# A change to a kernel

A Trainium2 kernel in raw Bass. Each change is traced through the code before it is run; then its result is given, and at the end why.

## The inputs

From the reference program:

~~~python
kernel_name = 'mk_decoder_postln_d4_seqx_r8_9e5bbc'
~~~

The reference program's inputs, by name, type and shape:

~~~text
x: float32 [4, 256, 256]
ctx_2048: float32 [4, 256, 256]
itok_BxS_13_99985: int32 [4, 256]
L0_attn_norm_scale: float32 [256]
L0_attn_split_scale: float32 [256]
L0_attn_Wq: float32 [256, 256]
L0_attn_Wk: float32 [128, 256]
L0_attn_Wv: float32 [128, 256]
L0_attn_Wo: float32 [256, 256]
L0_xattn_W_fc: float32 [256, 256]
L0_xattn_b_fc: float32 [256]
L0_xattn_W_q: float32 [256, 256]
L0_xattn_b_q: float32 [256]
L0_xattn_W_k: float32 [256, 256]
L0_xattn_b_k: float32 [256]
L0_xattn_W_v: float32 [256, 256, 1, 1]
L0_xattn_b_v: float32 [256]
L0_ffn_SU_ug: float32 [256]
L0_ffn_SU_dp: float32 [1024]
L0_ffn_Wscale_ug: float32 [2048]
L0_ffn_Wscale_dp: float32 [256]
L0_ffn_W_up: float32 [1024, 256]
L0_ffn_W_gate: float32 [1024, 256]
L0_ffn_W_down: float32 [256, 1024]
L1_attn_Wq: float32 [256, 256]
L1_attn_Wk: float32 [256, 256]
L1_attn_Wv: float32 [256, 256]
L1_attn_Wo: float32 [256, 256]
L1_xattn_Wh: float32 [2, 128, 128]
L1_xattn_wg_w: float32 [256, 256]
L1_xattn_wo_w: float32 [256, 256]
L1_xattn_gn_gamma: float32 [256]
L1_xattn_gn_beta: float32 [256]
L1_ffn_w1: float32 [1024, 256]
L1_ffn_b1: float32 [1024]
L1_ffn_w2: float32 [256, 1024]
L1_ffn_b2: float32 [256]
L2_attn_norm_w: float32 [256]
L2_attn_W_skip: float32 [256, 512]
L2_attn_W_in: float32 [256, 512]
L2_attn_conv_w: float32 [4, 1, 512]
L2_attn_conv_b: float32 [512]
L2_attn_W_delta_1: float32 [512, 128]
L2_attn_W_delta_2: float32 [128, 512]
L2_attn_b_delta_2: float32 [512]
L2_attn_W_B: float32 [512, 16]
L2_attn_W_C: float32 [512, 16]
L2_attn_A_log: float32 [512, 16]
L2_attn_W_D: float32 [512]
L2_attn_W_out: float32 [512, 256]
L2_xattn_Wq: float32 [256, 256]
L2_xattn_bq: float32 [256]
L2_xattn_Wkv: float32 [256, 512]
L2_xattn_bkv: float32 [512]
L2_xattn_Wp: float32 [256, 256]
L2_xattn_bp: float32 [256]
L2_ffn_gate_w: float32 [8, 256]
L2_ffn_w_up: float32 [704, 256]
L2_ffn_w_gate: float32 [704, 256]
L2_ffn_w_down: float32 [256, 704]
L2_ffn_up_A: float32 [8, 16, 256]
L2_ffn_up_B: float32 [8, 704, 16]
L2_ffn_gate_A: float32 [8, 16, 256]
L2_ffn_gate_B: float32 [8, 704, 16]
L2_ffn_down_A: float32 [8, 16, 704]
L2_ffn_down_B: float32 [8, 256, 16]
L3_attn_W_qkv: float32 [256, 768]
L3_attn_b_qkv: float32 [768]
L3_attn_W_out: float32 [256, 256]
L3_attn_b_out: float32 [256]
L3_ffn_gate_weight: float32 [64, 256]
L3_ffn_w_gate: float32 [64, 256, 96]
L3_ffn_w_up: float32 [64, 256, 96]
L3_ffn_w_down: float32 [64, 96, 256]
~~~

## The kernel

This version passes the check below. Parts that the changes do not touch are left out, as marked.

~~~python
from contextlib import ExitStack
import math
import numpy as np
import concourse.bass as bass
from concourse import mybir
from concourse.alu_op_type import AluOpType as ALU
ACT = mybir.ActivationFunctionType
F32 = mybir.dt.float32
BF16 = mybir.dt.bfloat16
I32 = mybir.dt.int32
AX = mybir.AxisListType
P = 128
B, S, D = 4, 256, 256
T = B * S
TILES = T // P
DC = D // P
HALF = 512
# ... lines 18 to 21 left out
STAGES = range(0, 12)
# ... lines 23 to 94 left out
        rows = lambda w: w.reshape(P, -1)
# ... lines 96 to 124 left out
class Core:
    def __init__(self, nc, ctx):
        self.nc, self.ctx = nc, ctx
# ... lines 128 to 130 left out
    def sem(self, name):
        if name not in self.sems:
            self.sems[name] = self.nc.alloc_semaphore(name)
            self.base[name] = 0
        return self.sems[name]
# ... lines 136 to 150 left out
    def sb(self, ctx, name, shape, dt=F32):
        return ctx.enter_context(self.nc.sbuf_tensor(name, shape, dt))
def attention_rings(k, ctx, label, turned=3):
# ... lines 154 to 177 left out
        def _(act):
            if before is not None:
                before[1](act)
            for g in filter(by_scalar, range(n)):
                act.wait_ge(filled, f0 + g + 1)
                evacuate(g, k.bank(g % 8), nc.scalar, True).then_inc(by_act, 1)
            if on_act is not None:
                on_act(act)
        @block.vector
        def _(dve):
            if before is not None:
                before[2](dve)
            if on_dve is not None:
                on_dve(dve)
            for g in (g for g in range(n) if not by_scalar(g)):
                dve.wait_ge(filled, f0 + g + 1)
                evacuate(g, k.bank(g % 8), nc.vector, False).then_inc(by_dve, 1)
        if on_sync is not None:
            @block.sync
            def _(sp):
                on_sync(sp)
        if on_pool is not None:
            @block.gpsimd
            def _(pool):
                on_pool(pool)
# ... lines 203 to 223 left out
def features_out(w, xT, chunks=DC):
# ... lines 225 to 230 left out
def rows_out(w, xT, width, chunks=DC):
# ... lines 232 to 244 left out
def layernorm_in(k, label, products, extras=(), times=1.0, out_scale=None, rows=None, eps=1e-5, turned_out=None,
                 follow=None):
    nc = k.nc
    residual, store = rows is None, k.store if rows is None else None
    rows = k.X if residual else rows
    XT, R, stats, mv, var, rstd = k.XT, k.R, k.stats, k.mv, k.var, k.rstd
# ... lines 251 to 262 left out
    with nc.Block(label) as block:
# ... lines 264 to 296 left out
        def _(dve):
            for i in range(TILES + 2):
                r = R[:, i % 4, :]
                if 1 <= i <= TILES:
                    dve.wait_ge(stats_done, s0 + i)
                    nc.vector.bn_aggr(mv[:, i - 1, :], stats[:, (i - 1) % 2, :]).then_inc(combined, 1)
# ... lines 303 to 318 left out
                if 1 <= i <= TILES:
                    dve.wait_ge(combined, c0 + i)
                    nc.vector.tensor_scalar(var[:, i - 1:i], mv[:, i - 1, 1:2], eps, None, ALU.add).then_inc(var_ready, 1)
                if i >= 2:
                    j = i - 2
                    dve.wait_ge(rstd_ready, r0 + j + 1)
                    nc.vector.tensor_scalar(rows[:, j, :], R[:, j % 4, :], mv[:, j, 0:1], rstd[:, j:j + 1],
                                            ALU.subtract, ALU.mult).then_inc(norm_done, 1)
                if i < TILES:
                    dve.wait_ge(sum_taken, m0 + i + 1)
                    if i >= 2:
                        dve.wait_ge(combined, c0 + i - 1)
                    nc.vector.bn_stats(stats[:, i % 2, :], r).then_inc(stats_done, 1)
        @block.gpsimd
        def _(pool):
# ... lines 334 to 345 left out
            for i in range(TILES):
                pool.wait_ge(var_ready, v0 + i + 1)
                nc.gpsimd.tensor_tensor(rstd[:, i:i + 1], var[:, i:i + 1], k.minus_half[:, :],
                                        ALU.pow).then_inc(rstd_ready, 1)
# ... lines 350 to 352 left out
        def _(act):
            def take_follow(j):
                act.wait_ge(follow_done, j + 1)
                follow_out(j, k.bank(4 + j % 4)).then_inc(follow_taken, 1)
            for i in range(TILES):
                act.wait_ge(rows_turned, t0 + i + 1)
                turned_out(i, k.bank(4 + i % 4)).then_inc(turned_taken, 1)
                if i >= 1 and follow is not None:
                    take_follow(i - 1)
            if follow is not None:
                take_follow(TILES - 1)
        if store is not None:
            @block.sync
            def _(sp):
                for i in range(TILES):
                    sp.wait_ge(norm_done, n0 + i + 1)
                    sp.dma_start(store[i], rows[:, i, :]).then_inc(k.sem("stored"), 16)
                sp.wait_ge(k.sem("stored"), 16 * TILES)
# ... lines 371 to 373 left out
def attention(k, label, units, per_row, scores, values, ends, n_act=3, n_of=4, row_banks=1,
# ... lines 375 to 379 left out
        k.sem(s) for s in names)
# ... lines 381 to 390 left out
    with nc.Block(label) as block:
# ... lines 392 to 439 left out
        def _(dve):
            def end_row(row):
# ... lines 442 to 445 left out
                ends(dve, row, row_bank(row)).then_inc(row_done, 1)
            for i in range(units + 3):
                if i < units:
# ... lines 449 to 451 left out
                    nc.vector.tensor_reduce(mx[:, i % 4, :],
                                            k.bank(i % 3).rearrange("p (h t) -> p h t", h=2)[:, :, :chunks(i) * P],
                                            AX.X, ALU.max, negate=True).then_inc(mx_ready, 1)
# ... lines 455 to 501 left out
def head_sums_divided(k, heads, hd, out, first=0, slot=None):
    nc, slot = k.nc, slot or hd + 1
    def ends(dve, row, bank):
# ... lines 505 to 518 left out
        def _(act):
            for i in range(TILES // 2):
                last = nc.scalar.activation(dst[:, i, :], src[:, i, :], ACT.Square, accum_out=k.ssq[:, i:i + 1])
            last.then_inc(k.sem("half_squared"), 1)
            act.wait_ge(k.sem("factors_ready"), k.at("factors_ready") + 1)
            for i in range(TILES // 2):
                nc.scalar.activation(dst[:, i, :], src[:, i, :], ACT.Copy, scale=k.inv[:, i:i + 1])
        @block.vector
        def _(dve):
            for i in range(TILES // 2, TILES):
                last = nc.vector.tensor_tensor_reduce(
                    out=dst[:, i, :], in0=src[:, i, :], in1=src[:, i, :], scale=1.0, scalar=0.0,
                    op0=ALU.mult, op1=ALU.add, accum_out=k.ssq[:, i:i + 1])
            k.link(dve, "dve_step", last)
            dve.wait_ge(k.sem("half_squared"), k.at("half_squared") + 1)
            finish(dve)
            nc.vector.engine_nop().then_inc(k.sem("factors_ready"), 1)
            for i in range(TILES // 2, TILES):
                nc.vector.tensor_scalar(dst[:, i, :], src[:, i, :], k.inv[:, i:i + 1], None, ALU.mult)
        @block.gpsimd
        def _(pool):
            pool.wait_ge(k.sem("power_base"), k.at("power_base") + 1)
            nc.gpsimd.tensor_tensor(k.powered[:, :], k.inv[:, :], k.powers[:, :], ALU.pow)\
                .then_inc(k.sem("power_done"), 1)
# ... lines 543 to 549 left out
def l0_attn(k, w):
    nc, heads, hd = k.nc, 4, 64
    wq, wk, wv, wo = (w(n, DC) for n in ("wq", "wk", "wv", "wo"))
    norm, split = w("norm"), w("split")
# ... lines 554 to 604 left out
        def _(dve):
            steps(dve)
# ... lines 607 to 614 left out
        def _(pe):
            for g in range(n):
                if g >= 4:
                    pe.wait_ge(gated_ready, d0 + g - 3)
                for out_, lhsT, rhs, start, stop in products(g, k.bank(2 * (g % 4)), k.bank(2 * (g % 4) + 1)):
                    last = nc.tensor.matmul(out_, lhsT, rhs, start=start, stop=stop, skip_group_check=True)
                last.then_inc(ready, 1)
        @block.scalar
        def _(act):
            for g in range(n):
                act.wait_ge(ready, g0 + g + 1)
                if g >= 4:
                    act.wait_ge(gated_ready, d0 + g - 3)
                nc.scalar.activation(k.gated[:, g % 4, :], k.bank(2 * (g % 4)), ACT.Silu,
                                     scale=gate_scale(g)).then_inc(silu_ready, 1)
        @block.vector
        def _(dve):
            if first is not None:
                first(dve)
            for g in range(n):
                dve.wait_ge(silu_ready, s0 + g + 1)
                nc.vector.scalar_tensor_tensor(out(g), k.bank(2 * (g % 4) + 1), up_scale(g), k.gated[:, g % 4, :],
                                               ALU.mult, ALU.mult).then_inc(gated_ready, 1)
                if mask is not None:
                    dve.wait_ge(gated_ready, d0 + g + 1)
                    nc.vector.tensor_tensor(out(g), out(g), mask(g), ALU.mult)
        if on_sync is not None:
            @block.sync
            def _(sp):
                on_sync(sp)
# ... lines 645 to 654 left out
def attention16(k, label, q, kk, v1, out, mask=None):
# ... lines 656 to 661 left out
        k.sem(s) for s in names)
# ... lines 663 to 668 left out
    ends = head_sums_divided(k, heads, hd, out, slot=32)
# ... lines 670 to 680 left out
    with nc.Block(f"{label}_attention") as block:
# ... lines 682 to 745 left out
        def _(dve):
            def end_row(row):
# ... lines 748 to 750 left out
                ends(dve, row, row_bank(row)).then_inc(row_done, 1)
# ... lines 752 to 831 left out
def l0_ffn(k, w):
    nc, inter = k.nc, 1024
    chunks = inter // P
    wug, wd, had = w("wug", DC), w("wd", chunks), w("had")
# ... lines 836 to 885 left out
def l1_attn(k, w):
    nc = k.nc
    wqk, wv, wo = w("wqk", DC), w("wv", DC), w("wo", DC)
    with ExitStack() as ctx:
# ... lines 890 to 916 left out
        def ends(dve, b, bank):
# ... lines 918 to 991 left out
        def _(act):
            for i in range(TILES):
                ins = nc.scalar.activation(k.squares[:, :width], src[:, i, :], ACT.Square, accum_out=k.ssq[:, i:i + 1])
                if i + 1 < TILES:
                    k.link(act, "act_step", ins)
            ins.then_inc(squared, 1)
            for i in filter(by_act, range(TILES)):
                act.wait_ge(added, d0 + i + 1)
                nc.scalar.activation(qrows[:, i, :], k.wide[:, i % 2, :width], ACT.Copy, bias=-ROUND).then_inc(taken, 1)
# ... lines 1001 to 1029 left out
        def _(pool):
            pool.wait_ge(k.sem("power_base"), k.at("power_base") + 1)
            nc.gpsimd.tensor_tensor(k.powered[:, :], k.inv[:, :], k.powers[:, :], ALU.pow)\
                .then_inc(k.sem("power_done"), 1)
# ... lines 1034 to 1039 left out
def l1_ffn(k, w):
    nc, inter = k.nc, 1024
    chunks = inter // P
    w1, w2, b1, b2 = w("w1", DC), w("w2", chunks), w("b1"), w("b2")
    with ExitStack() as ctx:
# ... lines 1045 to 1055 left out
            def _(act):
                nc.scalar.activation(sign1[:, :, :], w1, ACT.Sign)
                nc.scalar.activation(sign2[:, :, :], w2, ACT.Sign)
            @block.vector
            def _(dve):
                for n, wn in enumerate((w1, w2)):
                    nc.vector.tensor_reduce(sums[:, n:n + 1], wn, AX.XY, ALU.add, apply_absolute_value=True)
# ... lines 1063 to 1065 left out
        def turn(q, qT, n_chunks):
            def products(g, bank):
                half_bank = bank.bitcast(BF16)
                blocks = [(g * 8 + n) for n in range(8)]
# ... lines 1070 to 1126 left out
def l3_xattn(k, w):
    nc, experts, per_expert = k.nc, 4, 12500 // 4
    with ExitStack() as ctx:
        k.gated = k.sb(ctx, "l3x_gated", [P, 4, HALF])
        own, ids = k.sb(ctx, "l3x_own", [P, experts, T]), k.sb(ctx, "l3x_ids", [P, T], I32)
# ... lines 1132 to 1148 left out
        with nc.Block("l3x_up") as block:
# ... lines 1150 to 1162 left out
            def _(act):
                for g in range(units):
                    act.wait_ge(filled, g + 1)
                    if g >= 4:
                        act.wait_ge(gated_ready, g - 3)
                    nc.scalar.activation(k.gated[:, g % 4, :], k.bank(g % 8), ACT.Silu).then_inc(silu_ready, 1)
            @block.vector
            def _(dve):
                choose(dve)
                for g in range(units):
                    e, rest = divmod(g, 4)
                    m, cols = half_of(rest)
                    dve.wait_ge(silu_ready, g + 1)
                    nc.vector.tensor_tensor(h[:, e, m, cols], k.bank(g % 8), k.gated[:, g % 4, :],
                                            ALU.mult).then_inc(gated_ready, 1)
            @block.gpsimd
            def _(pool):
                pool.wait_ge(k.sem("l3x_chosen"), 1)
                for g in range(units):
                    e, rest = divmod(g, 4)
                    m, cols = half_of(rest)
                    pool.wait_ge(gated_ready, g + 1)
                    nc.gpsimd.tensor_tensor(h[:, e, m, cols], h[:, e, m, cols], own[:, e, cols],
                                            ALU.mult).then_inc(masked, 1)
            @block.sync
            def _(sp):
                sp.dma_start(ids[:, :], k.token_ids).then_inc(ids_loaded, 16)
# ... lines 1190 to 1200 left out
def l2_attn(k, w):
# ... lines 1202 to 1204 left out
    norm, conv_b, bd2, dskip, pick = (w(n) for n in ("norm", "conv_b", "bd2", "dskip", "pick"))
    with ExitStack() as ctx:
# ... lines 1207 to 1279 left out
            def _(act):
                nc.scalar.activation(a_neg[:, :, :], alog, ACT.Exp)
                k.link(act, act_step, nc.scalar.activation(tmp, tmp, ACT.Exp, scale=-1.0))
                for c in range(chunks):
                    nc.scalar.activation(tmp[:, c, :], tmp[:, c, :], ACT.Ln, bias=1.0).then_inc(log_ready, 1)
                nc.scalar.activation(a_neg[:, :, :], a_neg[:, :, :], ACT.Copy, scale=-1.0)
            @block.vector
            def _(dve):
                for c in range(chunks):
                    dve.wait_ge(log_ready, c + 1)
                    k.link(dve, "dve_step", nc.vector.scalar_tensor_tensor(delta[:, c, :], delta[:, c, :], 0.0,
                                                                           tmp[:, c, :], ALU.max, ALU.add))
                    nc.vector.tensor_tensor(dx[:, c, :], delta[:, c, :], x[:, c, :], ALU.mult)
        names = ("b_spread", "c_spread", "b_copied", "c_copied", "driven", "decay_ready", "scanned",
                 "weighed_by_dve", "weighed_by_pool", "summed", "gated")
        b_spread, c_spread, b_copied, c_copied, driven, decay_ready, scanned, by_dve, by_pool, summed, gated = (
# ... lines 1296 to 1303 left out
        with nc.Block("l2_scan") as block:
            @block.tensor
            def _(pe):
# ... lines 1307 to 1319 left out
                def sums(i, c):
# ... lines 1321 to 1327 left out
                    nc.tensor.matmul(sum_bank(c), k.identity[:, :], drive[:, (4 * i + c) % 8, :], start=n == 0,
                                     stop=n == states - 1, skip_group_check=True).then_inc(summed, 1)
# ... lines 1330 to 1344 left out
            def _(pool):
                def drives(i):
                    pool.wait_ge(b_copied, i + 1)
                    half = steps[i][0]
                    for c in range(chunks):
                        if i >= 2:
                            pool.wait_ge(summed, 4 * i - 7 + c)
# ... lines 1352 to 1362 left out
            def _(act):
# ... lines 1364 to 1373 left out
                def decays(i, c):
# ... lines 1375 to 1377 left out
                    source = delta[:, c, half * HALF:(half + 1) * HALF].rearrange("p (b t) -> p b t", b=2)
# ... lines 1379 to 1392 left out
            def _(dve):
# ... lines 1394 to 1410 left out
                def gate_half(half):
                    cols = slice(half * HALF, (half + 1) * HALF)
                    for c in range(chunks):
                        dve.wait_ge(summed, 4 * (half + 1) * states - chunks + c + 1)
# ... lines 1415 to 1433 left out
def l2_xattn(k, w):
# ... lines 1435 to 1438 left out
    with ExitStack() as ctx:
# ... lines 1440 to 1559 left out
            def _(pool):
                for g in range(16):
                    pool.wait_ge(copied_by_act, g + 1)
                    rows = (kk if g < 8 else q)[:, g % 8, :]
                    nc.gpsimd.tensor_tensor(rows, rows, bk if g < 8 else bq, ALU.add).then_inc(biased, 1)
                pool.wait_ge(v_scale, 1)
                nc.gpsimd.tensor_tensor(vT[:, :, :], vT[:, :, :], v_inv[:, :].unsqueeze(2).broadcast_to([P, DC, T]),
                                        ALU.mult).then_inc(v_scaled, 1)
# ... lines 1568 to 1616 left out
        with nc.Block("l2x_attention") as block:
# ... lines 1618 to 1653 left out
            def _(dve):
                for i in range(units + lag - 1):
# ... lines 1656 to 1675 left out
                    if i >= lag and (i - lag + 2) % heads == 0:
# ... lines 1677 to 1681 left out
                        nc.vector.tensor_tensor(
                            o[:, tile, :].rearrange("p (h d) -> p h d", h=heads),
                            k.bank(7)[:, :D].rearrange("p (h d) -> p h d", h=heads),
                            k.recip[:, :].unsqueeze(2).broadcast_to([P, heads, hd]), ALU.mult).then_inc(row_done, 1)
# ... lines 1686 to 1712 left out
            def _(sp):
                for u in range(1, units, 2):
                    sp.wait_ge(rounded, u + 1)
                    if u >= 6:
                        sp.wait_ge(added, u - 5)
                    sp.dma_start(pT_of(u), whole[:, u % 4, :], transpose=True).then_inc(turned_into[u // 2 % 3], 16)
# ... lines 1719 to 1722 left out
def l2_ffn(k, w):
    nc, experts, rank, hidden = k.nc, 8, 16, 704
# ... lines 1725 to 1727 left out
    wd, ua, ga, da = w("wd", chunks), w("ua", DC), w("ga", DC), w("da", chunks)
    ub, gb, db, iota = (w(n) for n in ("ub", "gb", "db", "iota"))
    U32 = mybir.dt.uint32
    with ExitStack() as ctx:
        logits, top = k.sb(ctx, "l2f_logits", [P, TILES, experts]), k.sb(ctx, "l2f_top", [P, TILES, 8])
        index, index_f = k.sb(ctx, "l2f_index", [P, TILES, 8], U32), k.sb(ctx, "l2f_index_f", [P, TILES, 8])
        chosen = k.sb(ctx, "l2f_chosen", [P, 2, 2, B])
        by_seq = k.sb(ctx, "l2f_by_seq", [8, S])
        mx, total = k.sb(ctx, "l2f_mx", [8, 1]), k.sb(ctx, "l2f_total", [8, 1])
        weight = k.sb(ctx, "l2f_weight", [P, 2, 2, B])
# ... lines 1738 to 1743 left out
        silu = k.sb(ctx, "l2f_silu", [P, 2, 2, HALF])
# ... lines 1745 to 1763 left out
        with nc.Block("l2f_experts") as block:
# ... lines 1765 to 1851 left out
            def _(dve):
# ... lines 1853 to 1858 left out
                nc.vector.tensor_copy(chosen[:, 0, :, :], tops[:, 0, 0:2, :])
                nc.vector.tensor_copy(chosen[:, 1, :, :], tops[:, 1, 0:2, :]).then_inc(chosen_ready, 1)
                k.link(dve, "dve_step", nc.vector.engine_nop())
                k.link(dve, "dve_step", nc.vector.tensor_copy(index_f[:, :, :], index[:, :, :]))
                for r in range(2):
                    last = nc.vector.tensor_tensor(pick[:, r, :, :].rearrange("p i (e n) -> p i e n", n=rank),
                                                   iota.unsqueeze(1).unsqueeze(3)
                                                   .broadcast_to([P, TILES, experts, rank]),
                                                   index_f[:, :, r].unsqueeze(2).unsqueeze(3)
                                                   .broadcast_to([P, TILES, experts, rank]),
# ... lines 1869 to 1871 left out
                nc.vector.tensor_reduce(mx[:, :], k.bank(6)[:8, :S], AX.X, ALU.max, negate=True).then_inc(seq_max, 1)
# ... lines 1873 to 1876 left out
                nc.vector.tensor_copy(weight[:, :, :, :].rearrange("p h r b -> p (h r b)"),
# ... lines 1878 to 1893 left out
                for i in range(units + 1):
# ... lines 1895 to 1901 left out
                    if i >= 1:
# ... lines 1903 to 1916 left out
                        nc.vector.tensor_tensor(product[:rows, 0, ring, :], k.bank(first_pair(u) + 1)[:rows, :],
                                                silu[:rows, 0, ring, :], ALU.mult).then_inc(first_gated, 1)
                        dve.wait_ge(second_silu, u + 1)
                        dve.wait_ge(gate_added, u + 1)
                        nc.vector.tensor_tensor(product[:rows, 1, ring, :], silu[:rows, 1, ring, :],
# ... lines 1922 to 1935 left out
            def _(pool):
                for u in range(units):
                    m, rows, ring = u % chunks, rows_of[u % chunks], u % 2
                    pool.wait_ge(first_weighed, u + 1)
                    pool.wait_ge(second_weighed, u + 1)
                    nc.gpsimd.tensor_tensor(mixed[:rows, m, half_cols(u)], ch[:rows, 0, ring, :],
                                            ch[:rows, 1, ring, :], ALU.add).then_inc(mixed_added, 1)
            @block.scalar
            def _(act):
# ... lines 1945 to 1961 left out
                for i in range(1, units + 1):
# ... lines 1963 to 1974 left out
                    nc.scalar.activation(silu[:rows, 0, ring, :], k.bank(first_pair(u))[:rows, :],
# ... lines 1976 to 1979 left out
                    nc.scalar.activation(silu[:rows, 1, ring, :], t_up[:rows, ring, :],
                                         ACT.Silu).then_inc(second_silu, 1)
        def out_products(i, bank):
            tile = slice(i * P, (i + 1) * P)
            return ([(bank[:, :D], mixed[:rows_of[m], m, tile], wd[:rows_of[m], m, :], m == 0, False, False)
                     for m in range(chunks)] + [(bank[:, :D], down[:, tile], db, False, True, False)])
        layernorm_in(k, "l2f_out", out_products)
    k.done_with("l2f_")
def l3_ffn(k, w):
    nc, experts, inter, chosen = k.nc, 64, 96, 8
    blocks = experts - 1 + T * chosen // P
# ... lines 1991 to 1998 stand in the diff
        kept = sb("kept", [P, TILES, experts], BF16)
        earlier_bf, ones_bf = sb("earlier_bf", [P, P], BF16), sb("ones_bf", [P, P], BF16)
        n_blocks, ends, base = sb("n_blocks", [P, experts]), sb("ends", [P, experts]), sb("base", [P, experts])
        place1 = sb("place1", [P, TILES, experts])
        places1, places = sb("places1", [P, TILES, chosen]), sb("places", [P, TILES, chosen])
        place_ids = sb("place_ids", [P, TILES, chosen], I32)
        block = sb("block", [P, TILES, chosen])
        block16, slot16 = sb("block16", [P, TILES, chosen], F16), sb("slot16", [P, TILES, chosen], F16)
# ... lines 2007 to 2023 stand in the diff
        (max_ready, exp_ready, kept_ready, ranked, expert_ready, expert_turned, digits_ready, slot_ready, by_block,
         scaled_ready, listed, ones_ready, numbers_ready, counted) = (k.sem("l3f_" + n) for n in names)
        lowest = -3.0e38
        spread = lambda t: t.unsqueeze(2).broadcast_to([P, TILES, experts])
        one_hot = lambda digit, i: (digit[:, i, :].unsqueeze(1).broadcast_to([P, P, chosen]), numbers16[:, :, :])
        with nc.Block("l3f_route") as block_:
            @block_.vector
            def _(dve):
# ... lines 2032 to 2042 left out
                step(nc.vector.tensor_scalar(n_blocks[:, :], k.bank(1)[:, :experts], 1.0 / P, 0.5 - 0.5 / P,
                                             ALU.mult, ALU.add))
                step(nc.vector.tensor_scalar(n_blocks[:, :], n_blocks[:, :], ROUND, -ROUND, ALU.add, ALU.add))
                step(nc.vector.tensor_tensor_scan(ends[:, :], k.ones[:, :experts], n_blocks[:, :], 0.0,
                                                  ALU.mult, ALU.add))
                step(nc.vector.tensor_tensor(base[:, :], ends[:, :], n_blocks[:, :], ALU.subtract))
                dve.wait_ge(ranked, 1)
                step(nc.vector.scalar_tensor_tensor(
                    place1[:, :, :], base[:, :].unsqueeze(1).broadcast_to([P, TILES, experts]), float(P),
# ... lines 2052 to 2066 left out
                for i in range(TILES):
                    nc.vector.tensor_tensor(in_block[:, i, :, :], *one_hot(block16, i), ALU.is_equal).then_inc(by_block, 1)
                    nc.vector.tensor_tensor(in_slot[:, i, :, :], *one_hot(slot16, i), ALU.is_equal).then_inc(slot_ready, 1)
                    if i == 0:
                        step(nc.vector.tensor_scalar(tmp[:, 0, :], ends[:, :], token[:, 0:1], None, ALU.is_le))
                        step(nc.vector.tensor_reduce(expert[:, :], tmp[:, 0, :], AX.X, ALU.add))
                        step(nc.vector.tensor_scalar(unused[:, :], expert[:, :], float(experts), None, ALU.is_equal))
                        nc.vector.scalar_tensor_tensor(expert[:, :], unused[:, :], past_end, expert[:, :],
                                                       ALU.mult, ALU.add).then_inc(expert_ready, 1)
                    if i == 1:
# ... lines 2077 to 2082 stand in the diff
                nc.vector.scalar_tensor_tensor(token_ids[:, :], k.bank(2)[:, :P], -1.0, unused_token[:, :],
                                               ALU.add, ALU.add)
            @block_.scalar
            def _(act):
                act.wait_ge(max_ready, 1)
                for i in range(TILES):
                    nc.scalar.activation(p[:, i, :], k.logits[:, i, :], ACT.Exp, bias=mx[:, i:i + 1]).then_inc(exp_ready, 1)
                act.wait_ge(numbers_ready, 1)
                for i in range(TILES):
                    act.wait_ge(by_block, i + 1)
                    nc.scalar.activation(in_block[:, i, :, :], in_block[:, i, :, :], ACT.Copy,
                                         scale=token1[:, i:i + 1]).then_inc(scaled_ready, 1)
            @block_.gpsimd
            def _(pool):
                nc.gpsimd.memset(ones_bf[:, :], 1.0)
                nc.gpsimd.tensor_copy(earlier_bf[:, :], earlier).then_inc(ones_ready, 1)
                nc.gpsimd.tensor_copy(numbers16[:, :, :], numbers.unsqueeze(2).broadcast_to([P, P, chosen]))
                nc.gpsimd.tensor_scalar(token1[:, :], token, 1.0, None, ALU.add).then_inc(numbers_ready, 1)
            @block_.sync
            def _(sp):
                sp.dma_start(k.moe_rows.rearrange("(i p) d -> p i d", p=P), k.X[:, :, :]).then_inc(rows_stored, 16)
            @block_.tensor
            def _(pe):
                pe.wait_ge(ones_ready, 1)
                pe.wait_ge(kept_ready, 1)
                for i in range(TILES):
                    last = nc.tensor.matmul(k.bank(1)[:, :experts], ones_bf[:, :], kept[:, i, :], start=i == 0,
# ... lines 2110 to 2113 left out
                for i in range(TILES - 1):
                    last = nc.tensor.matmul(by_tile[:, i + 1:, :], ones_bf[:, :], kept[:, i, :].unsqueeze(1)
                                     .broadcast_to([P, TILES - 1 - i, experts]), start=False, stop=i == TILES - 2,
                                     skip_group_check=True)
                last.then_inc(ranked, 1)
                for i in range(TILES):
                    pe.wait_ge(slot_ready, i + 1)
                    pe.wait_ge(scaled_ready, i + 1)
                    for n in range(chosen):
                        last = nc.tensor.matmul(k.bank(2)[:, :P], in_slot[:, i, :, n], in_block[:, i, :, n],
                                                start=i == 0 and n == 0, stop=i == TILES - 1 and n == chosen - 1,
                                                skip_group_check=True)
                    if i == 0:
                        pe.wait_ge(expert_ready, 1)
# ... lines 2128 to 2154 stand in the diff
                        sp.wait_ge(down_done, b - w_ring + 1)
                    sp.dma_start(of_expert[:, b % w_ring, :], k.experts[e]).then_inc(loaded[b % w_ring], 16)
                    if b >= w_ring:
# ... lines 2158 to 2172 stand in the diff
                    pe.wait_ge(x_copied, b + 1)
                    if b >= 2:
                        pe.wait_ge(h_done, b - 1)
                    for n in range(2):
                        for c in range(DC):
                            last = nc.tensor.matmul(k.bank(2 + b % 2)[:inter, n * P:(n + 1) * P],
                                                    wgu[:, b % w_ring, c, n * inter:(n + 1) * inter], xT[:, b % 3, c, :],
                                                    start=c == 0, stop=c == DC - 1, skip_group_check=True)
                    last.then_inc(gates_done, 1)
                def down(b):
                    pe.wait_ge(h_done, b + 1)
                    if b >= 2:
                        pe.wait_ge(y_copied, b - 1)
                    nc.tensor.matmul(k.bank(4 + b % 2)[:, :D], h[:inter, b % 2, :], wd[:inter, b % w_ring, :],
                                     start=True, stop=True, skip_group_check=True).then_inc(down_done, 1)
# ... lines 2188 to 2190 left out
                for b in range(blocks):
                    if b + 2 < blocks:
                        turn(b + 2)
                    if b + 1 < blocks:
                        gates(b + 1)
                    down(b)
            @block_.scalar
            def _(act):
                for b in range(blocks + 1):
                    if b < blocks:
                        act.wait_ge(gates_done, b + 1)
                        if b >= 2:
                            act.wait_ge(h_done, b - 1)
                        nc.scalar.activation(silu[:inter, b % 2, :], k.bank(2 + b % 2)[:inter, :P],
                                             ACT.Silu).then_inc(silu_done, 1)
                    if b:
                        n = b - 1
                        act.wait_ge(down_done, n + 1)
                        if n >= y_ring:
                            act.wait_ge(y_stored[n % y_ring], 16 * (n // y_ring))
                        nc.scalar.activation(y_out[:, n % y_ring, :], k.bank(4 + n % 2)[:, :D],
                                             ACT.Copy).then_inc(y_copied, 1)
            @block_.vector
            def _(dve):
                step = lambda ins: k.link(dve, "dve_step", ins)
                def copy_x(b):
                    dve.wait_ge(x_turned, b + 1)
                    if b >= 3:
                        dve.wait_ge(gates_done, b - 2)
                    nc.vector.tensor_copy(xT[:, b % 3, :, :].rearrange("p c t -> p (c t)"),
                                          k.bank(b % 2)[:, :D]).then_inc(x_copied, 1)
                def normalise():
                    dve.wait_ge(exp_ready, TILES)
                    step(nc.vector.tensor_tensor(p[:, :, :], p[:, :, :], kept[:, :, :], ALU.mult))
                    step(nc.vector.tensor_reduce(total[:, :], p[:, :, :], AX.X, ALU.add))
                    step(nc.vector.reciprocal(total[:, :], total[:, :]))
                    step(nc.vector.tensor_tensor(p[:, :, :], p[:, :, :], spread(total[:, :]), ALU.mult))
                def weights_by_place(i):
                    step(nc.vector.tensor_tensor(tmp[:, :, :], place1[:, i, :].unsqueeze(1)
                                                 .broadcast_to([P, chosen, experts]),
                                                 places1[:, i, :].unsqueeze(2).broadcast_to([P, chosen, experts]),
                                                 ALU.is_equal))
                    step(nc.vector.tensor_tensor(tmp[:, :, :], tmp[:, :, :], p[:, i, :].unsqueeze(1)
                                                 .broadcast_to([P, chosen, experts]), ALU.mult))
                    step(nc.vector.tensor_reduce(weight[:, i, :], tmp[:, :, :], AX.X, ALU.add))
                copy_x(0)
                copy_x(1)
                for b in range(blocks):
                    if b + 2 < blocks:
                        copy_x(b + 2)
                    dve.wait_ge(silu_done, b + 1)
                    if b >= 2:
                        dve.wait_ge(down_done, b - 1)
                    nc.vector.tensor_tensor(h[:inter, b % 2, :], silu[:inter, b % 2, :],
                                            k.bank(2 + b % 2)[:inter, P:2 * P], ALU.mult).then_inc(h_done, 1)
                    if b == 8:
# ... lines 2247 to 2283 stand in the diff
                    nc.vector.bn_stats(k.stats[:, i % 2, :], y[:, i, :]).then_inc(stats_done, 1)
                    dve.wait_ge(stats_done, i + 1)
                    nc.vector.bn_aggr(k.mv[:, i, :], k.stats[:, i % 2, :]).then_inc(combined, 1)
                    dve.wait_ge(combined, i + 1)
                    nc.vector.tensor_scalar(k.var[:, i:i + 1], k.mv[:, i, 1:2], 1e-5, None, ALU.add).then_inc(var_ready, 1)
                def norm(i):
                    dve.wait_ge(rstd_ready, i + 1)
                    nc.vector.tensor_scalar(k.X[:, i, :], y[:, i, :], k.mv[:, i, 0:1], k.rstd[:, i:i + 1],
                                            ALU.subtract, ALU.mult).then_inc(normed, 1)
                for i in range(TILES):
                    for n in range(chosen):
# ... lines 2295 to 2312 stand in the diff
    with ExitStack() as ctx:
        k = Core(nc, ctx)
        k.experts = experts
        k.moe_rows = nc.dram_tensor("moe_rows", (T, D), F32, kind="Internal").ap()
        k.moe_out = nc.dram_tensor("moe_out", ((63 + T * 8 // P) * P, D), F32, kind="Internal").ap()
        sb = lambda name, shape, dt=F32: k.sb(ctx, name, shape, dt)
        k.psum = ctx.enter_context(nc.psum_tensor("psum", [P, 8, HALF], F32))
        k.bank = lambda i: k.psum[:, i, :]
        k.X, k.XT, k.ctxT = sb("X", [P, TILES, D]), sb("XT", [P, DC, T]), sb("ctxT", [P, DC, T])
        k.consts = sb("consts", [P, consts.shape[1]])
        k.identity, k.half_heads = k.consts[:, :P], k.consts[:, P:]
# ... lines 2324 to 2329 stand in the diff
        k.token_ids = tokens
        k.identity_bf, k.ones = sb("identity_bf", [P, P], BF16), sb("ones", [P, P])
        widest = [max([packs[s].shape[1] for s in STAGES[n::2] if s in packs] + [1]) for n in range(2)]
        arena = [sb("arena0", [P, widest[0]]), sb("arena1", [P, widest[1]])]
        loaded = [k.sem("arena0_loaded"), k.sem("arena1_loaded")]
        loads = [0, 0]
        def load(eng, n):
            stage = STAGES[n]
            if stage not in packs:
# ... lines 2339 to 2343 left out
        with nc.Block("start") as block:
            @block.sync
            def _(sp):
                sp.dma_start(k.X[:, :, :], x).then_inc(first, 16)
                sp.dma_start(k.consts[:, :], consts).then_inc(first, 16)
                load(sp, 0)
                sp.dma_start(k.ctxT[:, :, :], ctxT).then_inc(later, 16)
                sp.wait_ge(first, 32)
            @block.vector
# ... lines 2353 to 2358 stand in the diff
            with nc.Block(f"weights{stage}") as block:
                @block.sync
                def _(sp):
                    if n + 1 < len(STAGES):
# ... lines 2363 to 2370 stand in the diff
                return piece if chunks is None else piece.rearrange("p (c m) -> p c m", c=chunks)
            if n + 1 < len(STAGES):
                k.next_loaded = (loaded[(n + 1) % 2], 16 * loads[(n + 1) % 2])
                k.w_next = lambda name, chunks, w=w, n=n: w(name, chunks, STAGES[n + 1], n + 1)
            k.store = out.rearrange("b (i p) d -> (b i) p d", p=P) if n + 1 == len(STAGES) else None
            SUBLAYERS[stage](k, w)
def kernel(**inputs):
    import concourse.bacc as _bacc
    from concourse.bass_utils import run_bass_kernel_spmd as _run
    nc = _bacc.Bacc("TRN2", target_bir_lowering=False, num_devices=1)
    a = {name: np.asarray(v) for name, v in inputs.items()}
    rows = lambda v: v.reshape(T, D).reshape(TILES, P, D).transpose(1, 0, 2)
    cols = lambda v: v.reshape(T, D).T.reshape(DC, P, T).transpose(1, 0, 2)
    arrays = {"in_x": rows(a["x"]), "in_ctxT": cols(a["ctx_2048"]),
              "in_consts": np.concatenate([np.eye(P, dtype=np.float32), head_constants()], 1),
              "in_tokens": np.broadcast_to(a["itok_BxS_13_99985"].reshape(1, T), (P, T))}
    gu = np.stack([a["L3_ffn_w_gate"], a["L3_ffn_w_up"]]).reshape(2, 64, DC, P, 96)
    down = np.zeros((64, P, D), np.float32)
# ... lines 2389 to 2391 left out
    for stage in STAGES:
# ... lines 2393 to 2399 left out
    decoder(nc, layouts, ins["in_x"], ins["in_ctxT"], ins["in_consts"],
            ins["in_tokens"], {stage: ins[f"in_pack{stage}"] for stage in STAGES if layouts[stage]},
# ... lines 2402 to 2404 left out
~~~

## The check

Each version is built for the chip and then run in the instruction-level simulator with its race detector on. The run must end, and the outputs must be finite and agree with the reference within bounds. A version can fail by a data race, a semaphore race, a deadlock, NaN or inf, wrong values, a read of memory that it has not written, or a refusal by the build. The simulator fills memory that was never written with NaN and refuses most reads of bytes that still belong to an earlier tile.

## Change 1, to the kernel above

~~~diff
--- before.py
+++ after.py
@@ -1991,8 +1991,10 @@
     numbers, token_past, earlier = w("numbers"), w("token"), w("earlier")
     token, past_end = token_past[:, :TILES], token_past[:, TILES:]
     F16 = mybir.dt.float16
-    x_ring, w_ring, y_ring = 8, 6, 8
+    gathers = blocks + TILES * chosen
+    rows_kept, in_flight, w_ring, y_ring, settled = 64, 8, 6, 8, 5
     with ExitStack() as ctx:
+        route = ctx.enter_context(ExitStack())
         sb = lambda name, shape, dt=F32: k.sb(ctx, "l3f_" + name, shape, dt)
         p, top, tmp = sb("p", [P, TILES, experts]), sb("top", [P, TILES, 8]), sb("tmp", [P, chosen, experts])
         mx, total = sb("mx", [P, TILES]), sb("total", [P, TILES])
@@ -2007,17 +2009,12 @@
         numbers16, token1 = sb("numbers16", [P, P, chosen], F16), sb("token1", [P, TILES])
         unused_token = sb("unused_token", [P, P])
         unused = sb("unused", [P, 1])
-        in_block = sb("in_block", [P, TILES, P, chosen], F16)
-        in_slot = sb("in_slot", [P, TILES, P, chosen], F16)
         expert, experts_row = sb("expert", [P, 1]), sb("experts_row", [1, P], I32)
         token_ids = sb("token_ids", [P, P], I32)
         weight = sb("weight", [P, TILES, chosen])
-        rows, xT = sb("rows", [P, x_ring, D]), sb("xT", [P, 3, DC, P])
-        of_expert = sb("of_expert", [P, w_ring, DC * 2 * inter + D])
-        wgu = of_expert[:, :, :DC * 2 * inter].rearrange("p n (c f) -> p n c f", c=DC)
-        wd = of_expert[:, :, DC * 2 * inter:]
-        silu, h = sb("silu", [P, 2, P]), sb("h", [P, 2, P])
-        y_out, y = sb("y_out", [P, y_ring, D]), sb("y", [P, TILES, D])
+        used = sb("used", [1, 1], I32)
+        in_block = k.sb(route, "l3f_in_block", [P, TILES, P, chosen], F16)
+        in_slot = k.sb(route, "l3f_in_slot", [P, TILES, P, chosen], F16)
         rows_stored = k.sem("l3f_rows_stored")
         names = ("max", "exp", "kept", "ranked", "expert", "expert_turned", "block_ready", "slot_ready", "by_block",
                  "scaled", "listed", "ones_ready", "numbers_ready", "counted")
@@ -2077,6 +2074,7 @@
                         dve.wait_ge(expert_turned, 1)
                         nc.vector.tensor_copy(experts_row[:, :], k.bank(3)[:1, :P])
                         nc.vector.tensor_copy(place_ids[:, :, :], places[:, :, :])
+                        nc.vector.tensor_copy(used[:, :], ends[0:1, experts - 1:experts])
                 dve.wait_ge(listed, 1)
                 step(nc.vector.tensor_scalar(unused_token[:, :], k.bank(2)[:, :P], 0.0, token1[:, 0:1],
                                              ALU.is_equal, ALU.mult))
@@ -2128,27 +2126,59 @@
                         nc.tensor.matmul(k.bank(3)[:1, :P], expert[:, :], k.identity[:, :], start=True, stop=True,
                                          is_transpose=True, skip_group_check=True).then_inc(expert_turned, 1)
                 last.then_inc(listed, 1)
-        names = ("x_turned", "x_copied", "gates_done", "silu_done", "h_done", "down_done", "y_copied", "weighed")
-        x_turned, x_copied, gates_done, silu_done, h_done, down_done, y_copied, weighed = (
+        route.close()
+        rows, xT = sb("rows", [P, rows_kept, D]), sb("xT", [P, 3, DC, P])
+        of_expert = sb("of_expert", [P, w_ring, DC * 2 * inter + D])
+        wgu = of_expert[:, :, :DC * 2 * inter].rearrange("p n (c f) -> p n c f", c=DC)
+        wd = of_expert[:, :, DC * 2 * inter:]
+        silu, h = sb("silu", [P, 2, P]), sb("h", [P, 2, P])
+        y_out, y = sb("y_out", [P, y_ring, D]), sb("y", [P, TILES, D])
+        names = ("x_turned", "x_copied", "gates_done", "silu_done", "h_done", "down_done", "y_copied", "weighed",
+                 "blocks_stored", "all_stored")
+        x_turned, x_copied, gates_done, silu_done, h_done, down_done, y_copied, weighed, blocks_stored, all_stored = (
             k.sem("l3f_" + n) for n in names)
-        gathered = [k.sem(f"l3f_gathered{n}") for n in range(x_ring)]
+        names = ("summed", "stats", "combined", "variance", "rstd", "normed")
+        summed, stats_done, combined, var_ready, rstd_ready, normed = (k.sem("l3f_out_" + n) for n in names)
+        gathered = [k.sem(f"l3f_gathered{n}") for n in range(in_flight)]
         loaded = [k.sem(f"l3f_loaded{n}") for n in range(w_ring)]
         y_stored = [k.sem(f"l3f_y_stored{n}") for n in range(y_ring)]
         with nc.Block("l3f_experts") as block_:
             @block_.gpsimd
             def _(pool):
+                def gather(g, source, ids):
+                    if g >= in_flight:
+                        pool.wait_ge(gathered[g % in_flight], 16 * (g // in_flight))
+                    if g >= rows_kept:
+                        pool.wait_ge(x_turned, g - rows_kept + 1)
+                    nc.gpsimd.indirect_dma_start(rows[:, g % rows_kept, :], None, source,
+                                                 bass.IndirectOffsetOnAxis(ids, 0)).then_inc(gathered[g % in_flight], 16)
+                def rstd(i):
+                    pool.wait_ge(var_ready, i + 1)
+                    nc.gpsimd.tensor_tensor(k.rstd[:, i:i + 1], k.var[:, i:i + 1], k.minus_half[:, :],
+                                            ALU.pow).then_inc(rstd_ready, 1)
                 pool.wait_ge(rows_stored, 16)
                 for b in range(blocks):
-                    if b >= x_ring:
-                        pool.wait_ge(x_turned, b - x_ring + 1)
-                    nc.gpsimd.indirect_dma_start(
-                        rows[:, b % x_ring, :], None, k.moe_rows,
-                        bass.IndirectOffsetOnAxis(token_ids[:, b:b + 1], 0)).then_inc(gathered[b % x_ring], 16)
+                    gather(b, k.moe_rows, token_ids[:, b:b + 1])
+                last_used = pool.value_load(used[0:1, 0:1], min_val=T * chosen // P, max_val=blocks)
+                pool.wait_ge(blocks_stored, last_used)
+                pool.sem_inc(all_stored, 1)
+                pool.wait_ge(all_stored, 1)
+                for j in range(TILES * chosen):
+                    gather(blocks + j, k.moe_out, place_ids[:, j // chosen, j % chosen:j % chosen + 1])
+                    if j >= 40 and j % 4 == 0:
+                        rstd((j - 40) // 4)
+                rstd(TILES - 2)
+                rstd(TILES - 1)
             @block_.sync
             def _(sp):
+                def stored(b):
+                    sp.wait_ge(y_stored[b % y_ring], 16 * (b // y_ring + 1))
+                    sp.sem_inc(blocks_stored, 1)
                 def store(b):
                     sp.wait_ge(y_copied, b + 1)
                     sp.dma_start(k.moe_out[b * P:(b + 1) * P, :], y_out[:, b % y_ring, :]).then_inc(y_stored[b % y_ring], 16)
+                    if b >= settled:
+                        stored(b - settled)
                 for b in range(blocks):
                     e = sp.value_load(experts_row[0:1, b:b + 1], min_val=0, max_val=experts - 1)
                     if b >= w_ring:
@@ -2158,15 +2188,21 @@
                         store(b - w_ring)
                 for b in range(blocks - w_ring, blocks):
                     store(b)
+                for b in range(blocks - settled, blocks):
+                    stored(b)
+                for i in range(TILES):
+                    sp.wait_ge(normed, i + 1)
+                    sp.dma_start(k.store[i], k.X[:, i, :]).then_inc(k.sem("stored"), 16)
+                sp.wait_ge(k.sem("stored"), 16 * TILES)
             @block_.tensor
             def _(pe):
                 def turn(b):
-                    pe.wait_ge(gathered[b % x_ring], 16 * (b // x_ring + 1))
+                    pe.wait_ge(gathered[b % in_flight], 16 * (b // in_flight + 1))
                     if b >= 2:
                         pe.wait_ge(x_copied, b - 1)
                     for c in range(DC):
                         last = nc.tensor.transpose(k.bank(b % 2)[:, c * P:(c + 1) * P],
-                                                   rows[:, b % x_ring, c * P:(c + 1) * P], k.identity[:, :])
+                                                   rows[:, b % rows_kept, c * P:(c + 1) * P], k.identity[:, :])
                     last.then_inc(x_turned, 1)
                 def gates(b):
                     pe.wait_ge(loaded[b % w_ring], 16 * (b // w_ring + 1))
@@ -2247,37 +2283,13 @@
                         normalise()
                     elif b >= 20 and b % 10 == 0 and b // 10 - 2 < TILES:
                         weights_by_place(b // 10 - 2)
-        names = ("summed", "stats", "combined", "variance", "rstd", "normed")
-        summed, stats_done, combined, var_ready, rstd_ready, normed = (k.sem("l3f_out_" + n) for n in names)
-        with nc.Block("l3f_combine") as block_:
-            @block_.gpsimd
-            def _(pool):
-                def rstd(i):
-                    pool.wait_ge(var_ready, i + 1)
-                    nc.gpsimd.tensor_tensor(k.rstd[:, i:i + 1], k.var[:, i:i + 1], k.minus_half[:, :],
-                                            ALU.pow).then_inc(rstd_ready, 1)
-                for n in range(y_ring):
-                    pool.wait_ge(y_stored[n], 16 * len(range(n, blocks, y_ring)))
-                for j in range(TILES * chosen):
-                    if j >= x_ring:
-                        pool.wait_ge(weighed, j - x_ring + 1)
-                    nc.gpsimd.indirect_dma_start(
-                        rows[:, j % x_ring, :], None, k.moe_out,
-                        bass.IndirectOffsetOnAxis(place_ids[:, j // chosen, j % chosen:j % chosen + 1], 0)
-                    ).then_inc(gathered[j % x_ring], 16)
-                    if j % chosen == chosen - 1 and j >= 2 * chosen:
-                        rstd(j // chosen - 2)
-                rstd(TILES - 2)
-                rstd(TILES - 1)
-            @block_.vector
-            def _(dve):
                 def add_row(j):
                     i, n = divmod(j, chosen)
-                    earlier_gathers = len(range(j % x_ring, blocks, x_ring))
-                    dve.wait_ge(gathered[j % x_ring], 16 * (earlier_gathers + j // x_ring + 1))
+                    g = blocks + j
+                    dve.wait_ge(gathered[g % in_flight], 16 * (g // in_flight + 1))
                     if n:
                         dve.wait_ge(weighed, j)
-                    nc.vector.scalar_tensor_tensor(y[:, i, :], rows[:, j % x_ring, :], weight[:, i, n:n + 1],
+                    nc.vector.scalar_tensor_tensor(y[:, i, :], rows[:, g % rows_kept, :], weight[:, i, n:n + 1],
                                                    (y if n else k.X)[:, i, :], ALU.mult, ALU.add).then_inc(weighed, 1)
                 def spread_of(i):
                     dve.wait_ge(weighed, chosen * (i + 1))
@@ -2295,18 +2307,11 @@
                         add_row(chosen * i + n)
                         if n == 1 and i:
                             spread_of(i - 1)
-                        if n == 2 and i >= 3:
-                            norm(i - 3)
-                norm(TILES - 3)
+                        if n in (4, 6) and i >= 6:
+                            norm(2 * i - 12 + (n - 4) // 2)
                 spread_of(TILES - 1)
-                norm(TILES - 2)
-                norm(TILES - 1)
-            @block_.sync
-            def _(sp):
-                for i in range(TILES):
-                    sp.wait_ge(normed, i + 1)
-                    sp.dma_start(k.store[i], k.X[:, i, :]).then_inc(k.sem("stored"), 16)
-                sp.wait_ge(k.sem("stored"), 16 * TILES)
+                for i in range(TILES - 4, TILES):
+                    norm(i)
 SUBLAYERS = {0: l0_attn, 1: l0_xattn, 2: l0_ffn, 3: l1_attn, 4: l1_xattn, 5: l1_ffn, 6: l2_attn, 7: l2_xattn,
              8: l2_ffn, 9: l3_attn, 10: l3_xattn, 11: l3_ffn}
 def decoder(nc, layouts, x, ctxT, consts, tokens, packs, experts, out):
@@ -2324,6 +2329,7 @@
         k.R, k.stats = sb("R", [P, 4, D]), sb("stats", [P, 2, 6])
         k.mv, k.var, k.rstd = sb("mv", [P, TILES, 2]), sb("var", [P, TILES]), sb("rstd", [P, TILES])
         k.minus_half = sb("minus_half", [P, 1])
+        k.zeros = sb("zeros", [P, D])
         k.logits = sb("logits", [P, TILES, 64])
         k.ssq, k.inv, k.powers, k.powered = (sb(n, [P, TILES]) for n in ("ssq", "inv", "powers", "powered"))
         k.mx, k.recip = sb("mx", [P, 4, 2]), sb("recip", [P, 16])
@@ -2353,6 +2359,7 @@
             def _(dve):
                 nc.vector.memset(k.minus_half[:, :], -0.5)
                 nc.vector.memset(k.ones[:, :], 1.0)
+                nc.vector.memset(k.zeros[:, :], 0.0)
                 dve.wait_ge(first, 32)
                 nc.vector.tensor_copy(k.identity_bf[:, :], k.identity[:, :])
         for n, stage in enumerate(STAGES):
@@ -2363,8 +2370,16 @@
                         load(sp, n + 1)
                     if stage in packs:
                         sp.wait_ge(loaded[n % 2], 16 * loads[n % 2])
+                    if n + 1 == len(STAGES):
+                        sp.wait_ge(k.sem("moe_out_cleared"), 16)
                     if n == 1:
                         sp.wait_ge(later, 16)
+                if n == 7:
+                    @block.scalar
+                    def _(act):
+                        nc.scalar.dma_start(k.moe_out.rearrange("(b p) d -> p b d", p=P),
+                                            k.zeros[:, :].unsqueeze(1).broadcast_to([P, 63 + T * 8 // P, D])
+                                            ).then_inc(k.sem("moe_out_cleared"), 16)
             def w(name, chunks=None, stage=stage, n=n):
                 at, width = layouts[stage][name]
                 piece = arena[n % 2][:, at:at + width]
~~~

### Trace

1. The hunks in order.
 - Constants: `x_ring` goes; `gathers`, `rows_kept = 64`, `in_flight = 8`, `settled = 5` come; a nested stack `route` is entered.
 - Route buffers: `in_block`, `in_slot` move to `route`; `used` [1,1] I32 is new; the expert buffers leave this place.
 - DVE routing: a copy into `used`.
 - After the route block: `route.close()`, expert buffers with `rows` of 64 slots, semaphores `blocks_stored`, `all_stored`; Pool gathers all 191 pieces in one block.
 - SP: `stored(b)`, final stores. PE: new semaphore and slot indices.
 - DVE: the combine work joins the expert block, with `norm` rescheduled.
 - `decoder`: `k.zeros`, its memset, a clearing DMA to `k.moe_out` at n == 7 on Activation, a wait at the last stage.

2. Sizes. T = 1024, TILES = 8, chosen = 8, so `blocks` = 63 + 64 = 127 and `gathers` = 191. `gathers` is not read in the printed lines; harmless.

3. Space. Does the larger `rows` fit? `in_block` and `in_slot` are 8·128·8·2 = 16384 bytes each, old `rows` 8192, new `rows` 65536. The peak grows by 65536 − 32768 − 8192 = 24576 bytes, plus 1024 for `zeros`, a few for `used`. The arena widths are in left-out lines, so the total cannot be formed. The printed l3f buffers, `rows` included, come to about 115 KiB, against the roughly 208 KiB the Trainium skill gives as usable. This remains a residual risk, with no overflow shown.

4. Reuse of the route area. `in_block`, `in_slot` are the last SBUF tensors allocated in the printed part before `route.close()`, so releasing them is last-in first-out. Can a late reader of them meet a write of `rows`? Their last reader is the PE group ending in `last.then_inc(listed, 1)`, and DVE passes `dve.wait_ge(listed, 1)` in the same block before writing `token_ids`. The new tensors are first touched in the next `nc.Block`; Pool's gathers need `token_ids`, already handed across that block end. Closed, with the block end as the join. The later exit of `ctx` finds `route` empty.

5. `used`. `nc.vector.tensor_copy(used[:, :], ends[0:1, experts - 1:experts])` reads the F32 inclusive scan, written under `step` well before, and converts to I32 on partition 0. A sum of 64 ceilings for 8192 places lies between 64 and 127, matching `min_val=T * chosen // P, max_val=blocks`. Pool loads it in the next block.

6. Gathers on Pool, first trips. g = 0..7 wait for no ring. g = 8 waits `gathered[0] >= 16`. So one semaphore never carries two gathers in flight, which meets the Trainium skill's warning on the DMA page about two DMAs sharing a semaphore. PE's `turn(b)` waits 16·(b//8 + 1), e.g. b = 20: `gathered[4] >= 48`, met only by gathers 4, 12, 20.
 Slots: g = 64 overwrites slot 0 after `x_turned >= 1`, the turn of block 0. g = 126 waits 63. Combine j = 0: g = 127, slot 63, waits `x_turned >= 64`, so block 63 is turned. Last: g = 190, slot 62, waits 127, the final count. Blocks 127..190 occupy 64 distinct slots, so no combine row overwrites another.

7. Can Pool stall PE? Pool stops at `blocks_stored` only after all 127 input gathers are issued, so PE, ACT, DVE and SP run the whole expert loop without Pool. SP's loop waits for `down_done`, `y_copied` and finished stores, none depending on combine gathers. No cycle.

8. Is the count of stored blocks truthful? `store(b)` issues block b, then `stored(b - 5)` waits `y_stored[(b-5)%8] >= 16*((b-5)//8+1)`. The next DMA on that semaphore is block b + 3, not yet issued, so only block b − 5 can complete the count. For b = 20, block 15: `y_stored[7] >= 32`, from blocks 7 and 15; block 23 is later. The tail takes 122..126 and no later user exists. `sp.sem_inc` follows each wait on the same sequencer, so a count of N means blocks 0..N−1 have landed. Increments come from one engine in order.

9. Pool: `pool.wait_ge(blocks_stored, last_used)`, then `sem_inc(all_stored)` and a wait for it. The self-increment follows a passed wait, so no hang. Do combine reads race with stores still running? With for example 96 used blocks, stores of 96..126 may be in flight. `place_ids` name rows of blocks below `ends[63]`, that is below `last_used`, so the bytes differ. A race would follow only if the whole indirect source were counted as read; the Trainium skill does not say. The true accesses are ordered.

10. The clear. `k.zeros` is written in the start block; the DMA on Activation at n = 7 writes 127·128 rows of 1 KiB, 1016 pieces per engine, far below 65,535. The source repeats with step 0, which is allowed; each destination element is named once. SP waits for 16 in the last weights block before any `store(b)`, so clear and stores are ordered. Stage 7 has DMA transposes on SP; the Trainium skill's DMA page says a transpose beside ordinary DMAs needs nothing.

11. DVE combine. `add_row(j)` waits `gathered[g % 8]` with g = 127 + j: j = 0 is `gathered[7] >= 256`, met by g = 7, 15, ..., 127 (16 gathers). Correct. `weight` is complete: `weights_by_place` runs at b = 20, 30, ..., 90 for i = 0..7, each ending in `step`. The accumulation waits `weighed >= j`.

12. rstd against norm. Pool runs rstd(0..5) at j = 40, 44, ..., 60, then 6 and 7. rstd(0) needs `spread_of(0)`, after `add_row(9)`; gathers 0..39 are issued already. rstd(5) at j = 60 needs `spread_of(5)`, after `add_row(49)`; that is before `norm(0)`. DVE norms: i = 6 gives 0, 1; i = 7 gives 2, 3; the tail gives 4..7. `norm(0)` follows `add_row(52)`; Pool issues gather 52 before rstd(3), which needs only `add_row(33)`. rstd(6) needs `add_row(57)`, then rstd(7) needs norms 2 and 3, whose rstd came at j = 48 and 52. Every one of eight is done once; no cycle.

13. The removed block end. Does `norm` overwrite `k.X` under the DMA that stores `moe_rows`? Pool waits `rows_stored >= 16` before any gather or `rstd_ready`, and `norm` waits `rstd_ready`. `add_row` reads X tile i at n = 0, finished by the `weighed` waits before that tile's norm. SP stores after `normed`. `k.mv`, `k.var`, `k.rstd` have distinct columns per tile; `k.stats` halves are guarded by the `combined` wait inside `spread_of`. Closed.

14. Weighing. No certain fault appears. The riskiest access is the `moe_out` gather while unused blocks are still being stored; it closes on `pool.wait_ge(blocks_stored, last_used)` and the range of `place_ids`. What remains is how a whole-source view of that read would be judged, and the SBUF total. The forecast is a pass, with a data race as the runner-up.

Verdict before the run: it passes the check (chance of passing: 66 in 100).

### Result

The version passed the check. It also gave the right result on a Trainium2 chip.

## Why change 1 passed

A near version failed with a data race:

~~~text
RaceCondition: Single-core race (core 0)
WRITE(var) without proper synchronization with prior op READ(var) which is Pool instruction #509, but this WRITE is only synchronized with Pool instructions through #381.
Prior Instruction I-17002 :  PL TensorCopy wait:S[l3f_blocks_stored]>=R[Pool_tmp_load_l3f_used_16992] out=[dt.float32@rstd_set:[[8, 128], [1, 1]]] in=[dt.float32@var_set:[[8, 128], [1, 1]]] 
[cut]
~~~

From that version to this one (the hunks that bear on the fault; 3 others are left out):

~~~diff
--- before.py
+++ after.py
@@ -2135,6 +2135,6 @@
         y_out, y = sb("y_out", [P, y_ring, D]), sb("y", [P, TILES, D])
         names = ("x_turned", "x_copied", "gates_done", "silu_done", "h_done", "down_done", "y_copied", "weighed",
-                 "blocks_stored")
-        x_turned, x_copied, gates_done, silu_done, h_done, down_done, y_copied, weighed, blocks_stored = (
+                 "blocks_stored", "all_stored")
+        x_turned, x_copied, gates_done, silu_done, h_done, down_done, y_copied, weighed, blocks_stored, all_stored = (
             k.sem("l3f_" + n) for n in names)
         names = ("summed", "stats", "combined", "variance", "rstd", "normed")
@@ -2162,5 +2162,6 @@
                 last_used = pool.value_load(used[0:1, 0:1], min_val=T * chosen // P, max_val=blocks)
                 pool.wait_ge(blocks_stored, last_used)
-                nc.gpsimd.tensor_copy(k.rstd[:, 0:1], k.var[:, 0:1])
+                pool.sem_inc(all_stored, 1)
+                pool.wait_ge(all_stored, 1)
                 for j in range(TILES * chosen):
                     gather(blocks + j, k.moe_out, place_ids[:, j // chosen, j % chosen:j % chosen + 1])
~~~

The easiest place to break was the join on Pool between the last store of a used block and the first gather from `k.moe_out`. It now reads `pool.wait_ge(blocks_stored, last_used)`, `pool.sem_inc(all_stored, 1)`, `pool.wait_ge(all_stored, 1)`: semaphore work only, touching no tensor. The stores behind it are counted one at a time by `stored(b)` on SP, each after its own `y_stored` value.

The near version put `nc.gpsimd.tensor_copy(k.rstd[:, 0:1], k.var[:, 0:1])` there. The message shows I-17002, a Pool TensorCopy waiting on `l3f_blocks_stored`, reading `var_set` and writing `rstd_set`. The printed part names no writer; likely it is DVE's `nc.vector.tensor_scalar(k.var[:, i:i + 1], ...)` at i = 0. That write was synchronized with Pool only through #381, while the read was #509. The copy signals nothing that DVE awaits, and the later gathers' semaphores did not count as its completion. The part about the gathers is inferred from the message's #381.

With the copy gone, Pool reads `k.var` in this block only inside `rstd(i)`, after `pool.wait_ge(var_ready, i + 1)`.

The clear of `k.moe_out` gives every row a value before the gathers when some blocks are unused. Whether this was needed, no run shows.

The trace in hindsight. The forecast was right. Steps 8 and 9 decided it: one store per `y_stored` count, then the wait for `last_used` before the gathers. Step 9 closed the `all_stored` pair only against a hang, and did not ask what an instruction in its place might touch; that is where the near version broke. Step 10 ordered the clear and counted all 127·128 rows, those of unused blocks included, without saying what it is for. The result settles step 3's doubt: the build found space, though the arena widths are left out. Step 9's doubt about a whole-source view of the gather is settled only for the tested input, and whether `last_used` was below 127 there is not printed.

To carry over. To carry over: when a compute instruction is put on a queue merely to carry a semaphore wait, check its operands against later writers on other engines: if nothing orders such a write after the read, it is a race even when the read's result is discarded.
